# A change to a kernel

A Trainium2 kernel in raw Bass. Each change is traced through the code before it is run; then its result is given, and at the end why.

## The inputs

From the reference program:

~~~python
kernel_name = 'mk_audio_tower_d2_tok_audfeat512_r4_de65a2'
~~~

The reference program's inputs, by name, type and shape:

~~~text
x: float32 [32, 256, 7]
L0_tok_W: float32 [128, 4680]
L0_tok_b: float32 [128]
L0_attn_Wq: float32 [128, 128]
L0_attn_bq: float32 [128]
L0_attn_Wk: float32 [128, 128]
L0_attn_bk: float32 [128]
L0_ffn_Wr: float32 [128, 8]
L0_ffn_br: float32 [8]
L0_ffn_W1: float32 [8, 128, 512]
L0_ffn_b1: float32 [8, 512]
L0_ffn_W2: float32 [8, 512, 128]
L0_ffn_b2: float32 [8, 128]
L1_attn_Wq: float32 [128, 128]
L1_attn_bq: float32 [128]
L1_attn_Wk: float32 [128, 128]
L1_attn_bk: float32 [128]
L1_attn_Wv: float32 [128, 128]
L1_attn_bv: float32 [128]
L1_attn_Wo: float32 [128, 128]
L1_attn_bo: float32 [128]
L1_attn_rel_k: float32 [137, 16]
L1_attn_rel_v: float32 [137, 16]
L1_ffn_gate_w: float32 [64, 128]
L1_ffn_w1: float32 [64, 128, 64]
L1_ffn_w3: float32 [64, 128, 64]
L1_ffn_w2: float32 [64, 64, 128]
L1_ffn_sw1: float32 [128, 128]
L1_ffn_sw3: float32 [128, 128]
L1_ffn_sw2: float32 [128, 128]
~~~

## The kernel

This version passes the check below. Parts that the changes do not touch are left out, as marked.

~~~python
import concourse.bass as bass
from concourse import mybir
from contextlib import ExitStack
import numpy as np
FP32 = mybir.dt.float32
FP32R = mybir.dt.float32r
BF16 = mybir.dt.bfloat16
U32 = mybir.dt.uint32
I32 = mybir.dt.int32
ALU = mybir.AluOpType
ACT = mybir.ActivationFunctionType
AX = mybir.AxisListType
P = 128
B, T, CIN, D = 32, 256, 7, 128
# ... lines 15 to 20 left out
class Bench:
# ... lines 22 to 31 left out
    def sb(self, name, shape, dt=FP32):
        return self.stack.enter_context(self.nc.sbuf_tensor(f"{self.stage}_{name}", shape, dt))
    def ps(self, name, shape, dt=FP32):
        return self.stack.enter_context(self.nc.psum_tensor(f"{self.stage}_{name}", shape, dt))
    def sem(self, name):
        self.sems.append(self.nc.alloc_semaphore(f"{self.stage}_{name}"))
        return self.sems[-1]
# ... lines 39 to 41 left out
        self.sb = {name: bench.sb(name, shape) for name, (shape, _) in tensors.items()}
# ... lines 43 to 48 left out
    def __init__(self, eng, sem, base=0):
        self.eng, self.sem, self.n = eng, sem, base
# ... lines 51 to 86 left out
    after, upto, ident = K["after"], K["upto"], K["ident"]
# ... lines 88 to 90 left out
        x1 = m.sb("x1", [P, 2, B * CIN])
# ... lines 92 to 110 left out
        bias = m.sb("bias", [P, D])
# ... lines 112 to 121 left out
        x_in, w_in, zeroed = m.sem("x_in"), m.sem("w_in"), m.sem("zeroed")
        vec, v_ready, e1_ready = m.sem("vec"), m.sem("v_ready"), m.sem("e1_ready")
# ... lines 124 to 364 left out
                def accumulate(b, s, first=False):
                    if s == 0:
                        pe.wait_ge(r2v_rest, b + 1)
                    if not first:
                        pe.wait_ge(feat_rest, 2 * b - 1 + s)
                    to = a3_ps[:, s].rearrange("p j c -> p (j c)")
                    for k in range(2):
                        if s == 1:
                            nc.tensor.matmul(to, after_r[:, P:T], r2v_p[k][:, 0, :], start=(k == 0), stop=False)
                        last = nc.tensor.matmul(to, after_r[:, 0:P], r2v_p[k][:, s, :],
                                                start=(k == 0 and s == 0), stop=(k == 1))
                    last.then_inc(acc_ready, 1)
# ... lines 377 to 477 left out
        vec, var_ready, std_ready = m.sem("vec"), m.sem("var_ready"), m.sem("std_ready")
# ... lines 479 to 506 left out
    return nc.scalar.activation(out, one_tile(h, n), ACT.Identity, bias=one_column(shift, n), scale=one_column(rstd, n))
# ... lines 508 to 510 left out
E1N, HID1, CAP, TOPK1 = 64, 64, 256, 2
SLOTS1 = E1N * CAP
REGION = (NT + 1) * P
# ... lines 514 to 517 left out
ROW_AT, SHARE_AT = D, D + 1
# ... lines 519 to 522 left out
def fuzzy_attention(nc, K, h, mean, rstd, stats, weights, x_slots, no_token, tables, cleared, behind):
    ident = K["ident"]
    INV = 1.0 / 0.3
    U = 8
    CT = 2 * G
    N = NT // CT
    NB = 5
    wide, small = [P, CT, E0], [P, CT]
# ... lines 531 to 534 left out
        wq_sb, wk_sb, bq_sb, bk_sb, gate_sb, bias_sb = (weights.sb[n] for n in "wq wk bq bk gate gate_bias".split())
        x = ring("x", [P, 2, D], U)
        xT, qT, kT = (ring(n, [P, T]) for n in ("xT", "qT", "kT"))
# ... lines 538 to 543 left out
        logit_ps, count_ps = (out_ps[k][:, 0, D:D + CT * E0].rearrange("p (t e) -> p t e", e=E0) for k in range(2))
# ... lines 545 to 549 left out
        at = [m.sb(f"at_u{j}", small, U32) for j in range(NB)]
        logits, mask = m.sb("logits", wide), m.sb("mask", wide)
        onehot, first = ring("onehot", wide), ring("first", small)
        both = [m.sb(f"both{j}", wide, BF16) for j in range(2)]
        before, chunk_sum = m.sb("before", [P, E0]), m.sb("chunk_sum", [P, E0])
# ... lines 555 to 561 left out
        tick = m.sb("tick", [P, 1])
# ... lines 563 to 749 left out
                def read_turned(b):
                    act.wait_ge(turned, b + 1)
                    if b >= 2:
                        act.wait_ge(qk_done, b - 1)
                    nc.scalar.activation(xT[b % 2][:], turn_ps[:, 0, :], ACT.Copy).then_inc(xT_ready, 1)
# ... lines 755 to 843 left out
                def scores(b):
                    r = b % 2
                    pe.wait_ge(qk_ready, b + 1)
                    if b >= 2:
                        pe.wait_ge(e_ready, b - 1)
                    for s in range(2):
                        last = nc.tensor.matmul(score_ps[r][:, s, 0:L], qT[r][:, s * P:(s + 1) * P],
                                                kT[r][:, 0:L], start=True, stop=True)
                    last.then_inc(score_done, 1)
# ... lines 853 to 881 left out
                def route(c):
                    pe.wait_ge(yT_ready, 2 * c + 2)
                    pe.wait_ge(h_ready, min(G * c + 9, B))
                    if c >= 1:
                        pe.wait_ge(both_ready, c)
                    for t in range(CT):
                        last = nc.tensor.matmul(logit_ps[:, t, :], yT[t // G][:, t % G, :], gate_sb[:],
                                                start=True, stop=True)
                    last.then_inc(logit_done, 1)
                def count(c):
                    j = c % 2
                    pe.wait_ge(both_ready, c + 1)
                    pe.wait_ge(h_ready, min(G * c + 10, B))
                    if c >= 1:
                        pe.wait_ge(at_ready, c)
                    nc.tensor.matmul(count_ps, K["after_b"][:], both[j][:], start=True, stop=False,
                                     skip_group_check=True)
                    for t in range(CT - 1):
                        n = CT - 1 - t
                        nc.tensor.matmul(count_ps[:, t + 1:CT, :], K["ones_b"][:],
                                         both[j][:, t:t + 1, :].to_broadcast([P, n, E0]),
                                         start=False, stop=False, skip_group_check=True)
                    nc.tensor.matmul(count_ps, K["ones_b"][:], before_b[j][:].unsqueeze(1).to_broadcast(wide),
                                     start=False, stop=True, skip_group_check=True).then_inc(count_done, 1)
# ... lines 906 to 962 left out
def experts_top1(nc, K, x_slots, y0_rows, tile_expert, tile_at, loaded):
    ident = K["ident"]
# ... lines 965 to 967 left out
    with Bench(nc, "exp0") as m:
# ... lines 969 to 972 left out
        xT = [m.sb(f"xT{j}", [P, P]) for j in range(2)]
        hid = [m.sb(f"hid{j}", [P, HC, P]) for j in range(2)]
        y = [m.sb(f"y{j}", [P, D]) for j in range(U)]
        tick = m.sb("tick", [P, 1])
# ... lines 977 to 988 left out
        with nc.Block() as block:
# ... lines 990 to 1061 left out
            def _(act):
                def read_turned(i, j):
                    n = U * i + j
                    act.wait_ge(turned, n + 1)
                    if old(i, j, 2):
                        act.wait_ge(hid_done, n - 1)
                    nc.scalar.activation(xT[j % 2][:], turn_ps[j % 2][:, 0:P], ACT.Copy).then_inc(xT_ready, 1)
# ... lines 1069 to 1127 left out
RB = 2
# ... lines 1129 to 1135 stand in the diff
NBLK = T // BQ
UB = 4
NU = NBLK // UB
# ... lines 1139 to 1144 stand in the diff
def near_tiles(blk):
# ... lines 1146 to 1158 left out
def relative_attention(nc, K, h, mean, rstd, stats, o_rows, q_rows, weights, x1_slots, xT_rows, placed):
    SCALE = 1.0 / float(D) ** 0.5
    ident = K["ident"]
# ... lines 1162 to 1174 stand in the diff
        rv = m.sb("rv", [P, 2, NBLK // 2, QUAD * HD])
# ... lines 1176 to 1181 left out
        t_flat = t_ps[:].rearrange("p t n k -> p t (n k)")
        rv_ps, o_t = t_flat[:, 0, 0:UB * QUAD * HD].rearrange("p (n c) -> p n c", n=UB), t_flat[:, 1, 0:T]
        pa_bank, pb_bank = m.ps("pa", [P, 2 * T]), m.ps("pb", [P, 2 * T])
        pa, pb = pa_bank[:, 0:T], pb_bank[:, 0:T]
# ... lines 1186 to 1206 stand in the diff
        first_real, rank_b = m.sb("first_real", small, BF16), m.sb("rank_b", [P, E1N], BF16)
        onehot = [m.sb(f"onehot{k}", wide, BF16) for k in range(TOPK1)]
        both = [m.sb(f"both{j}", wide, BF16) for j in range(2)]
        before, before_b, chunk_sum = m.sb("before", [P, E1N]), m.sb("before_b", [P, E1N], BF16), m.sb("chunk_sum", [P, E1N])
        work = [m.sb(f"work{k}", wide) for k in range(TOPK1)]
# ... lines 1212 to 1235 stand in the diff
            return not isinstance(b, int) or 0 <= b < B
        def after(b, n):
            return not isinstance(b, int) or b >= n
# ... lines 1239 to 1243 left out
            tail()
# ... lines 1245 to 1269 stand in the diff
                        if c == 1 and after(b, 1):
# ... lines 1271 to 1276 left out
                    sp.dma_start(rv_tok[:, s, :].rearrange("q (h d) -> q h d", h=H), diagonal).then_inc(rv_in, 16)
                def keep_turned(b):
                    sp.wait_ge(route_read, b + 1)
                    sp.dma_start(xT_rows[:, b * T:(b + 1) * T], turned1[b % 2][:, 0:T]).then_inc(xt_out[b % 2], 16)
                def step(b, r):
                    if after(b, 1):
# ... lines 1283 to 1297 stand in the diff
                    sp.wait_ge(xt_out[j], 16 * B // 2)
            @block.tensor
            def _(pe):
                def turn_x(b):
                    pe.wait_ge(x_ready, b + 1)
                    if after(b, 1):
                        pe.wait_ge(v_ready, b)
# ... lines 1305 to 1310 left out
                def project_q(b):
                    pe.wait_ge(kl_ready, b + 1)
                    nc.tensor.matmul(pa, wq_sb[:], xT[:], start=True, stop=True).then_inc(q_done, 1)
                def project_v(b):
                    pe.wait_ge(q_ready, b + 1)
# ... lines 1316 to 1318 left out
                    last.then_inc(v_done, 1)
# ... lines 1320 to 1326 stand in the diff
                            nc.tensor.matmul(s_ps[u % 2][:, n, :],
                                             q_head[r][qk][:, 4 * blk:4 * blk + 4].rearrange("p c h i -> p (c h i)"),
                                             k_p[r][kk][:],
# ... lines 1330 to 1335 stand in the diff
                            for c in range(4):
# ... lines 1337 to 1343 stand in the diff
                def turn_e(b, u):
                    pe.wait_ge(e_ready, NU * b + u + 1)
                    if after(b, 1) or u > 0:
# ... lines 1347 to 1356 stand in the diff
                    last.then_inc(t_done, 1)
                def positions(b, u):
                    pe.wait_ge(eT_a, NU * b + u + 1)
                    pe.wait_ge(eT_v, NU * b + u + 1)
# ... lines 1361 to 1395 left out
                def turn_n(b, s):
                    pe.wait_ge(o_ready, 2 * b + s + 1)
                    nc.tensor.transpose(pb[:, 0:P], o_norm[:].rearrange("p h d -> p (h d)"), ident[:])\
                        .then_inc(oT_done, 1)
# ... lines 1400 to 1419 stand in the diff
                    nc.tensor.matmul(count_ps, K["after_b"][:], both[j][:], start=True, stop=False, skip_group_check=True)
                    for t in range(CT1 - 1):
                        n = CT1 - 1 - t
                        nc.tensor.matmul(count_ps[:, t + 1:CT1, :], K["ones_b"][:],
                                         both[j][:, t:t + 1, :].to_broadcast([P, n, E1N]),
                                         start=False, stop=False, skip_group_check=True)
# ... lines 1426 to 1439 stand in the diff
                        project_out(b - 1, 0)
                    if u == 1 and have(b + 2):
# ... lines 1442 to 1480 left out
                def tail():
                    pe.wait_ge(rv_read, NU * B)
# ... lines 1483 to 1485 left out
                    pe.wait_ge(h_ready, 4 * B - 2)
# ... lines 1487 to 1493 stand in the diff
            @block.scalar
            def _(act):
                def read_x(b):
                    act.wait_ge(xT_done, b + 1)
                    nc.scalar.activation(xT[:], pa, ACT.Copy).then_inc(xT_ready, 1)
                def read_k(b, r):
                    act.wait_ge(k_done, b + 1)
                    if after(b, 2):
                        act.wait_ge(s_done, NU * (b - 1))
                    nc.scalar.activation(k_p[r][0][:], pa, ACT.Identity, bias=bk_sb[:]).then_inc(kh_ready, 1)
# ... lines 1504 to 1512 stand in the diff
                        act.wait_ge(s_done, NU * (b - 1))
                    for k in pairs:
                        for odd in range(2):
                            last = nc.scalar.activation(of_head(q_head[r][0], k, odd), of_pair(qT, k), ACT.Copy,
                                                        scale=mask2[32 * k:32 * k + 32, odd:odd + 1])
                        last.then_inc(qh_ready, 1)
                def exps(b, u):
# ... lines 1520 to 1522 left out
                    for n in range(UB):
                        last = nc.scalar.activation(e[u % 2][:, n, 0:L], s_ps[u % 2][:, n, 0:L], ACT.Exp,
                                                    bias=neg_max[u % 2][:, n:n + 1])
# ... lines 1526 to 1548 left out
                def rows(b):
                    n, t0 = b // RB % NX1, 2 * (b % RB)
                    act.wait_ge(rstd_ready, b + 1)
                    if b // RB >= NX1:
                        act.wait_ge(sent[n], SENT1 * (b // RB // NX1))
                    for t in range(2):
                        last = nc.scalar.activation(x1[n][:, t0 + t, :, 0:D],
                                                    h[:, 2 * b + t, :].unsqueeze(1).to_broadcast([P, TOPK1, D]),
# ... lines 1557 to 1583 stand in the diff
                    if u == 2:
                        read_o(b, 0)
                    read_eT(b, u)
                    if u == 1 and have(b + 2):
                        read_x(b + 2)
# ... lines 1589 to 1595 stand in the diff
                    if u == 0:
                        route(b, u)
# ... lines 1598 to 1601 left out
                    if have(b + 2):
# ... lines 1603 to 1607 left out
                        if u == 3:
# ... lines 1609 to 1618 stand in the diff
                        round_queries(b, b, range(4))
                    exps(0, 0)
                def tail():
# ... lines 1622 to 1628 stand in the diff
            @block.gpsimd
            def _(pool):
# ... lines 1631 to 1636 stand in the diff
                    mean_e, m2_e, mean_o, m2_o = (stats[:, 2 * b:2 * b + 2, k] for k in (1, 2, 4, 5))
                    pool.wait_ge(stats_ready, 2 * b + 2)
                    if b >= 1:
                        pool.wait_ge(rstd_ready, b)
                    if b >= 2:
                        pool.wait_ge(rows_ready, b - 1)
# ... lines 1643 to 1651 left out
                    for k in range(3):
                        link(nc.gpsimd.tensor_tensor(newton[:], root[:], root[:], ALU.mult))
                        link(nc.gpsimd.tensor_tensor(newton[:], newton[:], var[:], ALU.mult))
                        link(nc.gpsimd.tensor_scalar(newton[:], newton[:], -0.5, 1.5, ALU.mult, ALU.add))
# ... lines 1656 to 1670 stand in the diff
                        pool.wait_ge(sent[n], SENT1 * (q // NX1))
                    pool.wait_ge(rows_ready, RB * q + RB)
                    pool.wait_ge(place_ready, q + 1)
# ... lines 1674 to 1689 left out
                def send(q):
                    n = q % NX1
                    pool.wait_ge(share_ready, q + 1)
                    link(nc.gpsimd.tensor_tensor(tick[:], tick[:], tick[:], ALU.mult))
                    for t in range(CT1):
                        for k in range(TOPK1):
                            nc.gpsimd.indirect_dma_start(
# ... lines 1697 to 1716 stand in the diff
            @block.vector
            def _(dve):
# ... lines 1719 to 1729 left out
                def queries_remainder(b, r, pairs):
                    for k in pairs:
                        dve.wait_ge(qh_ready, 4 * b + k + 1)
                        for odd in range(2):
                            last = nc.vector.scalar_tensor_tensor(
# ... lines 1735 to 1748 stand in the diff
                        dve.wait_ge(pv_done, 2 * b - 2)
# ... lines 1750 to 1784 left out
                def add_out(b, s):
# ... lines 1786 to 1792 left out
                    nc.vector.bn_stats(one_tile(stats, j), hb).then_inc(stats_ready, 1)
                link = Chain(dve, vec)
                rank = rank_b[:].unsqueeze(1).to_broadcast(wide)
# ... lines 1796 to 1809 stand in the diff
                                                   ALU.is_equal)
                def choose_first(q):
                    j = q % 2
                    dve.wait_ge(top_ready, RB * q + RB)
                    if q >= 2:
                        dve.wait_ge(share_ready, q - 1)
                    link(nc.vector.tensor_scalar(first[j][:].rearrange("p k t -> p t k"), top_at[j][:, :, 0:TOPK1],
                                                 -1.0, float(E1N), ALU.mult, ALU.add))
                    link(nc.vector.tensor_tensor(first_real[:], first[j][:], K["real"][:, CT1 * q:CT1 * q + CT1]
                                                 .unsqueeze(1).to_broadcast(small), ALU.mult))
                    link(equal(q, 0))
                def choose_second(q):
                    if q >= 1:
                        dve.wait_ge(before_ready, q)
                    if q >= 1:
                        dve.wait_ge(count_done, q)
                    nc.vector.tensor_copy(before_b[:], before[:])
                    link(equal(q, 1))
                    nc.vector.tensor_tensor(both[q % 2][:], onehot[0][:], onehot[1][:], ALU.add).then_inc(both_ready, 1)
                def weigh(q):
                    dve.wait_ge(count_done, q + 1)
                    for k in range(TOPK1):
                        last = nc.vector.tensor_tensor(work[k][:], onehot[k][:], count_ps, ALU.mult)
                    last.then_inc(work_ready, 1)
                def places(q):
                    dve.wait_ge(work_ready, q + 1)
                    if q >= 2:
                        dve.wait_ge(share_ready, q - 1)
                    for k in range(TOPK1):
# ... lines 1839 to 1871 stand in the diff
                        maxima(b1, u1)
                    read_eT(b, u)
                    if u == 0:
# ... lines 1875 to 1880 left out
                        if have(b + 1) and after(b, 1):
                            queries_remainder(b + 1, 1 - r, (2, 3))
# ... lines 1883 to 1891 stand in the diff
                        read_ot(b, 0)
                        if have(b + 2):
                            queries_remainder(b + 2, r, (0,))
                    if u == 3:
                        if have(b - 1):
                            add_out(b - 1, 1)
# ... lines 1898 to 1904 stand in the diff
                        nc.vector.memset(v[j][:, :, :, :, HD:VC], 1.0)
# ... lines 1906 to 1915 left out
# ... lines 1916 to 1937 stand in the diff
def experts_top2(nc, K, h, x1_slots, y1_rows, xT_rows, w13, w2, sw1, sw3, sw2):
    ident = K["ident"]
# ... lines 1940 to 1952 left out
    with Bench(nc, "exp1") as m:
# ... lines 1954 to 1957 left out
        xT = [m.sb(f"xT{j}", [P, 2, CAP]) for j in range(2)]
        gate, half, hid = ([m.sb(f"{name}{j}", [2 * HID1, CAP]) for j in range(2)] for name in ("gate", "half", "hid"))
        tick = m.sb("tick", [P, 1])
# ... lines 1961 to 1969 left out
        sw_in, s_up, s_gate_ready, s_half_ready, s_hid_ready, s_done, s_added = (m.sem(n) for n in (
# ... lines 1971 to 2087 left out
                def read_turned(i, j):
                    n = U * i + j
                    act.wait_ge(turned, n + 1)
                    if old(i, j, 2):
                        act.wait_ge(up_done, n - 1)
                    nc.scalar.activation(xT[j % 2][:], turn_ps[j % 2][:], ACT.Copy).then_inc(xT_ready, 1)
# ... lines 2094 to 2231 left out
def shape_tables():
    f = np.float32
    p, col = np.arange(P)[:, None], np.arange(T)[None, :]
    after = (col > p).astype(f)
# ... lines 2236 to 2241 left out
    inc = {
# ... lines 2243 to 2250 left out
        "region": np.tile(REGION * np.arange(E0 + 1), (P, 1)),
        "expert_no": np.tile(np.arange(E0 + 1), (P, 1)),
        "spill": spill.reshape(P, TOPK1 * NT),
        "pair_row": pair_row.reshape(P, TOPK1 * NT),
        "rank0": np.tile(np.arange(E0, 0, -1), (P, 1)),
        "rank1": np.tile(np.arange(E1N, 0, -1), (P, 1)),
# ... lines 2257 to 2263 stand in the diff
def layouts(a):
# ... lines 2265 to 2277 left out
    lay = {
# ... lines 2279 to 2292 left out
        "rel_vends": np.stack([np.tile(rel_v[0], H), np.tile(rel_v[2 * MAX_REL], H)]),
# ... lines 2294 to 2316 left out
def build(nc, t, w, out):
    in_bf16 = ("after_b", "ones_b")
    x_slots = nc.dram_tensor("x_slots", (SLOTS0 + NT, DX), FP32, kind="Internal").ap()
    x1_slots = nc.dram_tensor("x1_slots", (SLOTS1 + PAIRS, DX), FP32, kind="Internal").ap()
# ... lines 2321 to 2327 stand in the diff
        stats, mean, rstd = m.sb("stats", [P, NT, 6]), m.sb("mean", [P, NT]), m.sb("rstd", [P, NT])
        cleared, cleared1, placed = m.sem("cleared"), m.sem("cleared1"), m.sem("placed")
        K = {n: m.sb(f"k_{n}", list(a.shape), BF16 if n in in_bf16 else FP32) for n, a in t.items()}
# ... lines 2331 to 2355 left out
def kernel(**inputs):
# ... lines 2357 to 2361 left out
    def dram(name, a):
        arrays[name] = a
        return nc.dram_tensor(name, a.shape, mybir.dt.from_np(a.dtype), kind="ExternalInput").ap()
# ... lines 2365 to 2370 left out
~~~

## The check

Each version is built for the chip and then run in the instruction-level simulator with its race detector on. The run must end, and the outputs must be finite and agree with the reference within bounds. A version can fail by a data race, a semaphore race, a deadlock, NaN or inf, wrong values, a read of memory that it has not written, or a refusal by the build. The simulator fills memory that was never written with NaN and refuses most reads of bytes that still belong to an earlier tile. The race detector takes semaphore waits and drains, with what follows from them, as order. Queue order serves between TensorE's matmuls and transposes, except in the row-tile case below; on another engine it does not order a compute instruction's write after an earlier compute instruction's read, whatever the distance. It also counts as data races, when nothing orders them, two engines on one PSUM bank and 32-partition quadrant, reads included; two matmuls from different row tiles of one tiling mode into one bank and quadrant; and two Pool instructions in which different Q7 cores both read or both write the same 16 partitions, the cores being counted from each operand's start partition. A wait on an engine's compute instruction covers its earlier compute instructions. Most reads of SBUF or PSUM bytes last written under another tensor's name are refused, padding included.

## Change 1, to the kernel above

~~~diff
--- before.py
+++ after.py
@@ -1129,7 +1129,7 @@
 CT1 = 2 * RB
 NC1 = B // RB
 NX1 = 3
-LAG_X, LAG_TOP, LAG_COUNT, LAG_PLACE = 3, 4, 6, 7
+LAG_X, LAG_TOP, LAG_CHOOSE, LAG_COUNT = 2, 3, 4, 5
 H, HD, MAX_REL = 8, 16, 68
 QUAD = 4
 BQ = 4 * QUAD
@@ -1139,6 +1139,7 @@
 GQ = UB * BQ
 KOFF = T
 KWIN = 2 * T
+NQ = T // QUAD
 VWIN = P + T
 VC = 2 * HD
 ROW = 2048 + QUAD * HD
@@ -1162,13 +1163,12 @@
     with Bench(nc, "rel") as m:
         wq_sb, bq_sb, wk_sb, bk_sb, wv_sb, bv_sb, wo_sb, bo_sb, vends_sb, ktab, vtab = (
             weights.sb[n] for n in "wq bq wk bk wv bv wo bo value_ends key_table value_table".split())
-        x, xT, qT = m.sb("x", [P, 2, D]), m.sb("xT", [P, T]), m.sb("qT", [P, T])
+        x, xT, qT = m.sb("x", [P, 2, D]), m.sb("xT", [P, T]), m.sb("qT", [P, QUAD, NQ])
         bq_scaled = m.sb("bq_scaled", [P, 1])
         k_p = [[m.sb(f"k{r}_{k}", [P, T], FP32R) for k in "hl"] for r in range(2)]
         v = [m.sb(f"v{r}", [P, 2, 2, H, VC]) for r in range(2)]
         q_head = [[m.sb(f"q_head{r}_{k}", [P, T // QUAD, H, QUAD], FP32R) for k in "hl"] for r in range(2)]
-        q_rep = m.sb("q_rep", [P, H, T // 2])
-        q_pos = [m.sb(f"q_pos{r}", [P, T // (2 * QUAD), H, QUAD]) for r in range(2)]
+        q_pos = [m.sb(f"q_pos{r}", [P, H, QUAD, NQ]) for r in range(2)]
         e = [m.sb(f"e{j}", [P, UB, T]) for j in range(2)]
         neg_max = [m.sb(f"neg_max{j}", [P, UB]) for j in range(2)]
         eT = [m.sb(f"eT{s}", [P, 2, NBLK // 2, P]) for s in range(2)]
@@ -1186,21 +1186,22 @@
         o_ps = pb.rearrange("p (g q) -> p g q", g=2)
         o_of = o_t.rearrange("p (h c) -> p h c", h=H)
         (zeroed, ready, x_ready, xT_done, xT_ready, q_done, k_done, q_ready, kh_ready, kl_ready, qh_ready, ql_ready,
-         q_out, q_in, qp_ready, v_done, v_ready, s_done, max_ready, e_ready, t_done, eT_a, eT_v, pv_done,
+         q_out, v_done, v_ready, s_done, max_ready, e_ready, t_done, eT_a, eT_v, pv_done,
          rv_done, rv_read, rv_out, rv_in, o_read, ot_done, ot_read, rden_ready, sum_ready, o_ready, oT_done, oT_ready,
          out_done, h_ready) = (
              m.sem(n) for n in (
                  "zeroed ready x_ready xT_done xT_ready q_done k_done q_ready kh_ready kl_ready qh_ready ql_ready "
-                 "q_out q_in qp_ready v_done v_ready s_done max_ready e_ready t_done eT_a eT_v pv_done "
+                 "q_out v_done v_ready s_done max_ready e_ready t_done eT_a eT_v pv_done "
                  "rv_done rv_read rv_out rv_in o_read ot_done ot_read rden_ready sum_ready o_ready oT_done oT_ready "
                  "out_done h_ready").split())
-        mask2, mask4 = K["mask2"], K["mask4"]
+        mask2 = K["mask2"]
+        pos_in = [m.sem(f"pos_in{r}") for r in range(2)]
         gate_sb = weights.sb["gate"]
         wide, small = [P, CT1, E1N], [P, TOPK1, CT1]
         center, spread, var, root, newton = (m.sb(n, [P, 2]) for n in "center spread var root newton".split())
         rstd1, shift1 = ([m.sb(f"{n}{j}", [P, 2]) for j in range(2)] for n in ("rstd1_", "shift1_"))
         x1 = [m.sb(f"x1_{n}", [P, CT1, TOPK1, DX]) for n in range(NX1)]
-        turned1 = [m.sb(f"turned1_{j}", [P, T + 2 * E1N]) for j in range(2)]
+        turned1 = [m.sb(f"turned1_{j}", [P, T]) for j in range(2)]
         top = [m.sb(f"top{j}", [P, CT1, 8]) for j in range(2)]
         top_at = [m.sb(f"top_at{j}", [P, CT1, 8], U32) for j in range(2)]
         first = [m.sb(f"first{j}", small, BF16) for j in range(2)]
@@ -1212,24 +1213,20 @@
         place = [m.sb(f"place{j}", small) for j in range(2)]
         odds = [m.sb(f"odds{j}", small) for j in range(2)]
         valid, row, other, sig, share_of = (m.sb(n, small) for n in "valid row other sig share_of".split())
-        one_more, tick = m.sb("one_more", small), m.sb("tick", [P, 1])
+        tick = m.sb("tick", [P, 1])
         sums, over = m.sb("sums", [P, CT1]), m.sb("over", [P, CT1])
         at = [m.sb(f"at{n}", small, U32) for n in range(NX1)]
-        to_turn, logit_ps = t_flat[:, 1, 0:T], t_flat[:, 1, T:T + 2 * E1N].rearrange("p (t e) -> p t e", t=2)
-        count_ps = t_flat[:, 1, 0:CT1 * E1N].rearrange("p (t e) -> p t e", t=CT1)
-        (stats_ready, gp, rstd_ready, rows_ready, routed, route_read, top_ready, odds_ready, vec, both_ready, count_done,
-         work_ready, place_ready, before_ready, share_ready, one_ready,
-         sig_ready, sums_ready, over_ready) = (m.sem(n) for n in (
-             "stats_ready gp rstd_ready rows_ready routed route_read top_ready odds_ready vec both_ready count_done "
-             "work_ready place_ready before_ready share_ready one_ready "
-             "sig_ready sums_ready over_ready").split())
+        to_turn, logit_ps = t_flat[:, 1, 0:T], t_flat[:, 1, 0:2 * E1N].rearrange("p (t e) -> p t e", t=2)
+        count_ps = t_flat[:, 1, T:T + CT1 * E1N].rearrange("p (t e) -> p t e", t=CT1)
+        (stats_ready, gp, rstd_ready, rows_ready, rows_turned, route_read, logit_done, top_ready, odds_ready, vec, both_ready, count_done,
+         work_ready, place_ready, before_ready, share_ready, over_ready) = (m.sem(n) for n in (
+             "stats_ready gp rstd_ready rows_ready rows_turned route_read logit_done top_ready odds_ready vec both_ready count_done "
+             "work_ready place_ready before_ready share_ready over_ready").split())
         xt_out = [m.sem(f"xt_out{j}") for j in range(2)]
         sent = [m.sem(f"sent{n}") for n in range(NX1)]
         SENT1 = 16 * CT1 * TOPK1
         def chunk_at(bb, lag):
             return (bb - lag) // RB if bb >= lag and (bb - lag) % RB == 0 and (bb - lag) // RB < NC1 else None
-        def logits_of(b):
-            return turned1[(b + 1) % 2][:, T:T + 2 * E1N].rearrange("p (t e) -> p t e", t=2)
         def of_chunk(name, q):
             return K[name][:].rearrange("p (k n) -> p k n", k=TOPK1)[:, :, CT1 * q:CT1 * q + CT1]
         def have(b):
@@ -1245,25 +1242,25 @@
         def of_head(q, k, odd):
             return q[32 * k:32 * k + 32, :, 2 * k + odd, :]
         def of_pair(q, k):
-            return q[32 * k:32 * k + 32].rearrange("p (g i) -> p g i", i=QUAD)
+            return q[32 * k:32 * k + 32].rearrange("p i g -> p g i")
         def ahead(b, u, n):
             return (b + (u + n) // NU, (u + n) % NU)
         with nc.Block() as block:
             @block.sync
             def _(sp):
-                def repeat_queries(b, r):
+                def spread_queries(b, r):
                     sp.wait_ge(q_ready, b + 1)
-                    for f in range(2):
-                        sp.dma_start(q_rows[r][:, f], qT[:].rearrange("p (u f t) -> p u f t", f=2, u=NU)[:, :, f])\
-                            .then_inc(q_out, 16)
-                    sp.wait_ge(q_out, 32 * b + 32)
-                    if after(b, 1):
-                        sp.wait_ge(qp_ready, b)
+                    if after(b, 2):
+                        sp.wait_ge(s_done, NU * (b - 1))
+                    sp.dma_start(q_rows[r], qT[:]).then_inc(q_out, 16)
+                    sp.wait_ge(q_out, 16 * b + 16)
+                    if b < 2:
+                        sp.wait_ge(zeroed, 3 * b + 3)
                     for f in range(2):
                         for i in range(QUAD):
                             at = 64 * f + HD * i
-                            sp.dma_start(q_rep[at:at + HD],
-                                         q_rows[r][:, f].rearrange("(h d) u t -> d h (u t)", d=HD)).then_inc(q_in, 16)
+                            sp.dma_start(q_pos[r][at:at + HD, :, i], q_rows[r][:, i].rearrange("(h d) g -> d h g", d=HD))\
+                                .then_inc(pos_in[r], 16)
                 def turn_rows(b, s):
                     sp.wait_ge(rv_read, NU * b + 2 * s + 2)
                     for c in range(4):
@@ -1283,15 +1280,15 @@
                         turn_rows(b - 1, 1)
                     turn_rows(b, 0)
                     if have(b + 2):
-                        repeat_queries(b + 2, r)
-                    if b >= LAG_X:
-                        keep_turned(b - LAG_X)
-                repeat_queries(0, 0)
-                repeat_queries(1, 1)
+                        spread_queries(b + 2, r)
+                    if b > LAG_X:
+                        keep_turned(b - LAG_X - 1)
+                spread_queries(0, 0)
+                spread_queries(1, 1)
                 for b in range(B):
                     step(b, b % 2)
                 turn_rows(B - 1, 1)
-                for b in range(B - LAG_X, B):
+                for b in range(B - LAG_X - 1, B):
                     keep_turned(b)
                 sp.wait_ge(rv_in, 16 * 2 * B)
                 for j in range(2):
@@ -1320,7 +1317,6 @@
                 def content(b, u, r):
                     if u == 0:
                         pe.wait_ge(ql_ready, 4 * b + 4)
-                        pe.wait_ge(qp_ready, b + 1)
                     for n in range(UB):
                         blk = UB * u + n
                         for qk, kk in THREE:
@@ -1330,6 +1326,8 @@
                                              start=((qk, kk) == (0, 0) and n % 2 == 0), stop=False,
                                              skip_group_check=True)
                 def position_scores(b, u, r):
+                    if u == 0:
+                        pe.wait_ge(pos_in[r], 16 * 2 * QUAD * (b // 2 + 1))
                     for k in range(2):
                         for f in range(2):
                             n = 2 * f + k
@@ -1337,7 +1335,7 @@
                                 off = KOFF - BQ * (UB * u + n) - QUAD * c
                                 last = nc.tensor.matmul(
                                     s_ps[u % 2][32 * c:32 * c + 32, n, 0:L],
-                                    q_pos[r][64 * f:64 * f + 64, 8 * u + 4 * k + c].rearrange("p h i -> p (h i)"),
+                                    q_pos[r][64 * f:64 * f + 64, :, :, 4 * (UB * u + n) + c].rearrange("p h i -> p (h i)"),
                                     ktab[64 * f:64 * f + 64, off:off + L], start=False, stop=True,
                                     skip_group_check=True)
                     last.then_inc(s_done, 1)
@@ -1347,10 +1345,12 @@
                         pe.wait_ge(rv_read, NU * b + u)
                     if u % 2 == 1 and (u > 1 or after(b, 1)):
                         pe.wait_ge(ot_read, 2 * b + u // 2)
-                    if u == 2 and b >= LAG_X:
-                        pe.wait_ge(route_read, b - LAG_X + 1)
-                    if u == 0 and chunk_at(b - 1, LAG_COUNT) is not None:
-                        pe.wait_ge(work_ready, chunk_at(b - 1, LAG_COUNT) + 1)
+                    if u == 0 and b > LAG_X:
+                        pe.wait_ge(route_read, b - LAG_X)
+                    if u == 2 and b >= LAG_TOP:
+                        pe.wait_ge(top_ready, b - LAG_TOP + 1)
+                    if u == 2 and chunk_at(b, LAG_COUNT) is not None:
+                        pe.wait_ge(work_ready, chunk_at(b, LAG_COUNT) + 1)
                     for t in range(2):
                         for n in range(UB):
                             last = nc.tensor.transpose(t_ps[:, t, n, :], e[u % 2][:, n, t * P:(t + 1) * P], ident[:])
@@ -1400,20 +1400,22 @@
                 def project_out(b, s):
                     pe.wait_ge(oT_ready, 2 * b + s + 1)
                     nc.tensor.matmul(pb[:, P:2 * P], oT[:], wo_sb[:], start=True, stop=True).then_inc(out_done, 1)
-                def route_rows(b):
-                    if b < B:
-                        pe.wait_ge(rows_ready, b + 1)
+                def turn_x1(b):
+                    pe.wait_ge(rows_ready, b + 1)
                     if b >= 1:
-                        pe.wait_ge(route_read, b)
-                    if b < B:
-                        for t in range(2):
-                            last = nc.tensor.transpose(to_turn[:, t * P:(t + 1) * P],
-                                                       x1[b // RB % NX1][:, 2 * (b % RB) + t, 0, 0:D], ident[:])
-                    if b >= 1:
-                        for t in range(2):
-                            last = nc.tensor.matmul(logit_ps[:, t, :], turned1[(b - 1) % 2][:, t * P:(t + 1) * P],
-                                                    gate_sb[:], start=True, stop=True, skip_group_check=True)
-                    last.then_inc(routed, 1)
+                        pe.wait_ge(top_ready, b)
+                    if b + LAG_X >= LAG_COUNT:
+                        pe.wait_ge(work_ready, (b + LAG_X - LAG_COUNT) // RB + 1)
+                    for t in range(2):
+                        last = nc.tensor.transpose(to_turn[:, t * P:(t + 1) * P],
+                                                   x1[b // RB % NX1][:, 2 * (b % RB) + t, 0, 0:D], ident[:])
+                    last.then_inc(rows_turned, 1)
+                def logits(b):
+                    pe.wait_ge(route_read, b + 1)
+                    for t in range(2):
+                        last = nc.tensor.matmul(logit_ps[:, t, :], turned1[b % 2][:, t * P:(t + 1) * P],
+                                                gate_sb[:], start=True, stop=True, skip_group_check=True)
+                    last.then_inc(logit_done, 1)
                 def count(q):
                     j = q % 2
                     pe.wait_ge(both_ready, q + 1)
@@ -1426,14 +1428,13 @@
                     nc.tensor.matmul(count_ps, K["ones_b"][:], before_b[:].unsqueeze(1).to_broadcast(wide),
                                      start=False, stop=True, skip_group_check=True).then_inc(count_done, 1)
                 def route(bb, u):
-                    if u == 1 and LAG_X <= bb <= B + LAG_X:
-                        if bb > B and chunk_at(bb - 1, LAG_COUNT) is not None:
-                            pe.wait_ge(work_ready, chunk_at(bb - 1, LAG_COUNT) + 1)
-                        route_rows(bb - LAG_X)
-                    if u == 3 and chunk_at(bb, LAG_COUNT) is not None:
-                        if bb >= B:
-                            pe.wait_ge(route_read, min(bb - LAG_X, B) + 1)
-                        count(chunk_at(bb, LAG_COUNT))
+                    if u == 1:
+                        if LAG_TOP <= bb < B + LAG_TOP:
+                            logits(bb - LAG_TOP)
+                        if chunk_at(bb, LAG_COUNT) is not None:
+                            count(chunk_at(bb, LAG_COUNT))
+                    if u == 3 and LAG_X <= bb < B + LAG_X:
+                        turn_x1(bb - LAG_X)
                 def slot(b, u, r):
                     turn_e(b, u)
                     if u == 1 and have(b - 1):
@@ -1487,7 +1488,7 @@
                     turn_n(B - 1, 1)
                     project_out(B - 1, 1)
                     pe.wait_ge(ot_read, 2 * B)
-                    for bb in range(B, B + LAG_PLACE + 1):
+                    for bb in range(B, B + LAG_COUNT):
                         for u in range(NU):
                             route(bb, u)
                 run(slot, head, tail)
@@ -1504,9 +1505,10 @@
                 def read_q(b):
                     act.wait_ge(q_done, b + 1)
                     if after(b, 1):
-                        act.wait_ge(q_out, 32 * b)
+                        act.wait_ge(q_out, 16 * b)
                         act.wait_ge(ql_ready, 4 * b)
-                    nc.scalar.activation(qT[:], pa, ACT.Identity, bias=bq_scaled[:], scale=SCALE).then_inc(q_ready, 1)
+                    nc.scalar.activation(qT[:], pa.rearrange("p (g i) -> p i g", i=QUAD), ACT.Identity, bias=bq_scaled[:],
+                                         scale=SCALE).then_inc(q_ready, 1)
                 def round_queries(b, r, pairs):
                     act.wait_ge(q_ready, b + 1)
                     if after(b, 2):
@@ -1557,27 +1559,24 @@
                                                     ACT.Identity, bias=shift1[b % 2][:, t:t + 1],
                                                     scale=rstd1[b % 2][:, t:t + 1])
                     last.then_inc(rows_ready, 1)
-                def read_route(b):
-                    act.wait_ge(routed, b + 1)
+                def read_turned(b):
+                    act.wait_ge(rows_turned, b + 1)
                     if b >= 2:
                         act.wait_ge(xt_out[b % 2], 16 * (b // 2))
-                    if b >= 3:
-                        act.wait_ge(top_ready, b - 2)
-                    lo, hi = (0 if b < B else T), (T + 2 * E1N if b else T)
-                    nc.scalar.activation(turned1[b % 2][:, lo:hi], t_flat[:, 1, lo:hi], ACT.Copy).then_inc(route_read, 1)
+                    nc.scalar.activation(turned1[b % 2][:], to_turn, ACT.Copy).then_inc(route_read, 1)
                 def read_odds(q):
                     act.wait_ge(top_ready, RB * q + RB)
                     if q >= 2:
-                        act.wait_ge(share_ready, q - 1)
+                        act.wait_ge(over_ready, q - 1)
                     nc.scalar.activation(odds[q % 2][:], top[q % 2][:, :, 0:TOPK1].rearrange("p t k -> p k t"), ACT.Exp,
                                          scale=-1.0).then_inc(odds_ready, 1)
                 def route(bb, u):
-                    if u == 0 and LAG_X <= bb < B + LAG_X:
+                    if u == 1 and LAG_X <= bb < B + LAG_X:
                         rows(bb - LAG_X)
                     if u == 0 and chunk_at(bb, LAG_COUNT) is not None:
                         read_odds(chunk_at(bb, LAG_COUNT))
-                    if u == 1 and LAG_X <= bb <= B + LAG_X:
-                        read_route(bb - LAG_X)
+                    if u == 3 and LAG_X <= bb < B + LAG_X:
+                        read_turned(bb - LAG_X)
                 def slot(b, u, r):
                     if u == 0 and have(b - 1):
                         read_o(b - 1, 1)
@@ -1589,7 +1588,7 @@
                     b1, u1 = ahead(b, u, 1)
                     if have(b1):
                         exps(b1, u1)
-                    if u == 1:
+                    if u == 3:
                         route(b, u)
                     if u == 0 and have(b - 1):
                         read_n(b - 1, 0)
@@ -1609,10 +1608,12 @@
                             round_queries(b + 2, r, (1, 2, 3))
                     if u % 2 == 0:
                         read_rv(b, u)
+                    if u == 1:
+                        route(b, u)
                 def head():
                     act.wait_ge(ready, 3)
-                    act.wait_ge(zeroed, 4)
                     for b in range(2):
+                        act.wait_ge(zeroed, 3 * b + 2)
                         read_x(b)
                         read_k(b, b)
                         read_q(b)
@@ -1622,7 +1623,7 @@
                     read_o(B - 1, 1)
                     read_n(B - 1, 0)
                     read_n(B - 1, 1)
-                    for bb in range(B, B + LAG_PLACE + 1):
+                    for bb in range(B, B + LAG_COUNT):
                         for u in range(NU):
                             route(bb, u)
                 run(slot, head, tail)
@@ -1631,6 +1632,7 @@
                 for r in range(2):
                     for k in range(2):
                         nc.gpsimd.memset(q_head[r][k][:].bitcast(FP32), 0.0).then_inc(zeroed, 1)
+                    nc.gpsimd.memset(q_pos[r][:], 0.0).then_inc(zeroed, 1)
                 link = Chain(pool, gp)
                 def factors(b):
                     j = b % 2
@@ -1656,15 +1658,6 @@
                         link(nc.gpsimd.tensor_tensor(root[:] if k < 2 else rstd1[j][:], root[:], newton[:], ALU.mult))
                     link(nc.gpsimd.tensor_tensor(center[:], center[:], rstd1[j][:], ALU.mult))
                     nc.gpsimd.tensor_scalar(shift1[j][:], center[:], -0.5, None, ALU.mult).then_inc(rstd_ready, 1)
-                def add_one(q):
-                    pool.wait_ge(odds_ready, q + 1)
-                    if q >= 1:
-                        pool.wait_ge(sig_ready, q)
-                    nc.gpsimd.tensor_scalar(one_more[:], odds[q % 2][:], 1.0, None, ALU.add).then_inc(one_ready, 1)
-                def sum_scores(q):
-                    pool.wait_ge(sig_ready, q + 1)
-                    link(nc.gpsimd.tensor_tensor(sums[:], sig[:, 0], sig[:, 1], ALU.add))
-                    nc.gpsimd.tensor_scalar(sums[:], sums[:], 1e-20, None, ALU.add).then_inc(sums_ready, 1)
                 def locate(q):
                     n, tiles = q % NX1, slice(CT1 * q, CT1 * q + CT1)
                     if q >= NX1:
@@ -1697,20 +1690,15 @@
                                 x1_slots[:], bass.IndirectOffsetOnAxis(ap=at[n][:, k, t:t + 1], axis=0),
                                 x1[n][:, t, k, :], None).then_inc(sent[n], 16)
                 def route(q):
-                    sum_scores(q)
                     locate(q)
                     send(q)
                 link(nc.gpsimd.memset(tick[:], 0.0))
                 pool.wait_ge(placed, 16)
                 for b in range(B):
-                    q = chunk_at(b, LAG_COUNT - 1)
-                    if q is not None:
-                        add_one(q)
+                    if chunk_at(b, LAG_CHOOSE) is not None:
+                        route(chunk_at(b, LAG_CHOOSE))
                     factors(b)
-                    if q is not None:
-                        route(q)
-                for q in range(NC1 - LAG_COUNT // RB + 1, NC1):
-                    add_one(q)
+                for q in range(NC1 - LAG_CHOOSE // RB, NC1):
                     route(q)
                 for n in range(NX1):
                     pool.wait_ge(sent[n], SENT1 * len(range(n, NC1, NX1)))
@@ -1735,14 +1723,6 @@
                                 of_head(q_head[r][1], k, odd), of_pair(qT, k), mask2[32 * k:32 * k + 32, odd:odd + 1],
                                 of_head(q_head[r][0], k, odd).bitcast(FP32), ALU.mult, ALU.subtract)
                         last.then_inc(ql_ready, 1)
-                def position_queries(b, r):
-                    dve.wait_ge(q_in, 16 * 2 * QUAD * (b + 1))
-                    if after(b, 2):
-                        dve.wait_ge(s_done, NU * (b - 1))
-                    nc.vector.tensor_tensor(
-                        q_pos[r][:], q_rep[:].rearrange("p h (g i) -> p g h i", i=QUAD),
-                        mask4[:].unsqueeze(1).unsqueeze(1).to_broadcast([P, T // (2 * QUAD), H, QUAD]),
-                        ALU.mult).then_inc(qp_ready, 1)
                 def read_v(b, r):
                     dve.wait_ge(v_done, b + 1)
                     if after(b, 2):
@@ -1796,14 +1776,14 @@
                 def best(b):
                     q, t0 = b // RB, 2 * (b % RB)
                     j = q % 2
-                    dve.wait_ge(route_read, b + 2)
+                    dve.wait_ge(logit_done, b + 1)
                     if q >= 2:
                         dve.wait_ge(odds_ready, q - 1)
                     for t in range(2):
-                        last = nc.vector.max(top[j][:, t0 + t], logits_of(b)[:, t])
+                        last = nc.vector.max(top[j][:, t0 + t], logit_ps[:, t])
                     link(last)
                     for t in range(2):
-                        last = nc.vector.max_index(top_at[j][:, t0 + t], top[j][:, t0 + t], logits_of(b)[:, t])
+                        last = nc.vector.max_index(top_at[j][:, t0 + t], top[j][:, t0 + t], logit_ps[:, t])
                     last.then_inc(top_ready, 1)
                 def equal(q, k):
                     return nc.vector.tensor_tensor(onehot[k][:], rank, first_real[:, k].unsqueeze(2).to_broadcast(wide),
@@ -1839,33 +1819,34 @@
                         last = nc.vector.tensor_reduce(place[q % 2][:, k], work[k][:], AX.X, ALU.add)
                     last.then_inc(place_ready, 1)
                 def scores(q):
-                    dve.wait_ge(one_ready, q + 1)
+                    dve.wait_ge(odds_ready, q + 1)
                     if q >= 1:
                         dve.wait_ge(share_ready, q)
-                    nc.vector.reciprocal(sig[:], one_more[:]).then_inc(sig_ready, 1)
-                def over_sums(q):
-                    dve.wait_ge(sums_ready, q + 1)
+                    link(nc.vector.tensor_scalar(sig[:], odds[q % 2][:], 1.0, None, ALU.add))
+                    link(nc.vector.reciprocal(sig[:], sig[:]))
+                    link(nc.vector.tensor_tensor(sums[:], sig[:, 0], sig[:, 1], ALU.add))
+                    link(nc.vector.tensor_scalar(sums[:], sums[:], 1e-20, None, ALU.add))
                     nc.vector.reciprocal(over[:], sums[:]).then_inc(over_ready, 1)
                 def accumulate(q):
                     link(nc.vector.tensor_reduce(chunk_sum[:], both[q % 2][:].rearrange("p t e -> p e t"), AX.X, ALU.add))
                     nc.vector.tensor_tensor(before[:], before[:], chunk_sum[:], ALU.add).then_inc(before_ready, 1)
                 def route(bb, u):
-                    if u == 2:
+                    if u == 1:
                         if LAG_TOP <= bb < B + LAG_TOP:
                             best(bb - LAG_TOP)
                         if chunk_at(bb, LAG_COUNT) is not None:
-                            choose_second(chunk_at(bb, LAG_COUNT))
-                        if chunk_at(bb, LAG_PLACE) is not None:
-                            places(chunk_at(bb, LAG_PLACE))
-                            over_sums(chunk_at(bb, LAG_PLACE))
+                            weigh(chunk_at(bb, LAG_COUNT))
+                    if u == 2:
+                        if chunk_at(bb, LAG_CHOOSE) is not None:
+                            choose_first(chunk_at(bb, LAG_CHOOSE))
+                        if chunk_at(bb, LAG_COUNT) is not None:
+                            places(chunk_at(bb, LAG_COUNT))
+                            scores(chunk_at(bb, LAG_COUNT))
                     if u == 3:
-                        if chunk_at(bb, LAG_PLACE) is not None:
-                            accumulate(chunk_at(bb, LAG_PLACE))
-                        if chunk_at(bb, LAG_COUNT - 1) is not None:
-                            choose_first(chunk_at(bb, LAG_COUNT - 1))
+                        if chunk_at(bb, LAG_CHOOSE) is not None:
+                            choose_second(chunk_at(bb, LAG_CHOOSE))
                         if chunk_at(bb, LAG_COUNT) is not None:
-                            scores(chunk_at(bb, LAG_COUNT))
-                            weigh(chunk_at(bb, LAG_COUNT))
+                            accumulate(chunk_at(bb, LAG_COUNT))
                 def slot(b, u, r):
                     b1, u1 = ahead(b, u, 1)
                     if have(b1):
@@ -1883,9 +1864,9 @@
                     if u == 1:
                         if have(b - 1):
                             add_out(b - 1, 0)
+                        route(b, u)
+                        if have(b - 1):
                             combine(b - 1, 1)
-                        if have(b + 1) and after(b, 1):
-                            position_queries(b + 1, 1 - r)
                     if u == 2:
                         if have(b + 2):
                             keys_remainder(b + 2, r)
@@ -1898,7 +1879,8 @@
                         combine(b, 0)
                         if have(b + 2):
                             queries_remainder(b + 2, r, (1,))
-                    route(b, u)
+                    if u >= 2:
+                        route(b, u)
                 def head():
                     for j in range(2):
                         nc.vector.memset(e[j][:, :, L:T], 0.0)
@@ -1916,22 +1898,19 @@
                     nc.vector.tensor_tensor(vends_sb[:], vends_sb[:], bv_sb[:].unsqueeze(1).to_broadcast([P, 2, D]),
                                             ALU.add).then_inc(ready, 1)
                     dve.wait_ge(ready, 3)
-                    dve.wait_ge(zeroed, 4)
                     for b in range(2):
                         read_x(b)
                         keys_remainder(b, b)
                         queries_remainder(b, b, range(4))
                         if b == 0:
                             read_v(0, 0)
-                    position_queries(0, 0)
-                    position_queries(1, 1)
                     maxima(0, 0)
                 def tail():
                     read_ot(B - 1, 1)
                     add_out(B - 1, 0)
                     combine(B - 1, 1)
                     add_out(B - 1, 1)
-                    for bb in range(B, B + LAG_PLACE + 1):
+                    for bb in range(B, B + LAG_COUNT):
                         for u in range(NU):
                             route(bb, u)
                 run(slot, head, tail)
@@ -2257,7 +2236,6 @@
         "multiples": np.tile(P * np.arange(NT), (P, 1)),
         "tile_no": np.tile(np.arange(ST0), (P, 1)),
         "mask2": p // HD % 2 == np.arange(2),
-        "mask4": p // HD % QUAD == np.arange(QUAD),
         "low_part": -np.stack([low_of >= LOWS, low_of >= 3 * P // 4], 1).astype(f),
     }
     return {n: np.ascontiguousarray(a, dtype=f) for n, a in inc.items()}
@@ -2321,7 +2299,7 @@
     y0_rows = nc.dram_tensor("y0_rows", (ROWS0 + PADS0, D), FP32, kind="Internal").ap()
     y1_rows = nc.dram_tensor("y1_rows", (PAIRS + SLOTS1, D), FP32, kind="Internal").ap()
     o_rows = [nc.dram_tensor(f"o_rows{r}", (160, ROW), FP32, kind="Internal").ap() for r in range(2)]
-    q_rows = [nc.dram_tensor(f"q_rows{r}", (P, 2, NU, T // (2 * NU)), FP32, kind="Internal").ap() for r in range(2)]
+    q_rows = [nc.dram_tensor(f"q_rows{r}", (P, QUAD, NQ), FP32, kind="Internal").ap() for r in range(2)]
     xT_rows = nc.dram_tensor("xT_rows", (P, NT * P), FP32, kind="Internal").ap()
     with Bench(nc, "all") as m:
         h = m.sb("h", [P, NT, D])
~~~

### Trace

1. The diff, in order:
 - Constants: LAG_X 2, LAG_TOP 3, LAG_CHOOSE 4, LAG_COUNT 5, NQ = 64.
 - `qT` becomes [P, 4, 64] and `q_pos` [P, 8, 4, 64]; `q_rep` and `mask4` go.
 - Semaphores `q_in`, `qp_ready`, `routed`, `one_ready`, `sig_ready`, `sums_ready` go; `pos_in[r]`, `rows_turned`, `logit_done` come.
 - `turned1` loses its logit columns. `logit_ps` moves to columns 0:128 of `t_flat[:, 1]`, `count_ps` to 256:512.
 - sync: `spread_queries`, and `keep_turned` one step later.
 - tensor: `pos_in` wait, new lhsT slice, `turn_e` waits, `turn_x1`, `logits`, a new `route`.
 - scalar: `read_q` layout, `read_turned`, `read_odds`, `zeroed` waits, route slots.
 - gpsimd: memset of `q_pos`; `add_one` and `sum_scores` go.
 - vector: `position_queries` goes, `best` reads PSUM, `scores` is a chain, route moved.
 - tables and `q_rows` shape.

2. Query layout. `qT[p,i,g]` = `pa[p,4g+i]`. The DMA writes `q_pos[64f+16i+d, h, i, g]` from row 16h+d, index (i, g); shapes are [16, 8, 64] on both sides. All else stays 0.0 from the memset, which is what mask4 produced. The old group was 8u+4k+c in half f, globally 16u+8f+4k+c; the new `4 * (UB * u + n) + c` with n = 2f+k equals it. The last is 4·15+3 = 63, inside 64. Strides 256 (h) and 64 (i) merge to 32 columns of step 64. `of_pair` gives [32, 64, 4], as `of_head` does. The layout is equivalent.

3. Does a spread overwrite something still read? For b=0, sync waits `zeroed` 3, after the three memsets of r=0; for b=1 it waits 6. Scalar waits 2 and 5, covering both q_head buffers of that r. Vector lost its `zeroed` wait, but it writes `q_head[r][1]` only after `qh_ready`, which scalar raised after its wait. For b=2 the wait is `s_done` 4·1 = 4, so batch 0's position matmuls are finished, and those had waited `pos_in[0]` 128 = 8 DMAs of 16; both `q_pos[0]` and `q_rows[0]` are free. For b=31 the wait is 120. `q_out` has one DMA in flight, waited at 16b+16. `read_q(b)` waits `q_out` 16b and `ql_ready` 4b. These places close.

4. Can sync stall the loop? Step b's spread(b+2) needs `s_done` 4(b+1) and `q_ready` b+3. `read_q(b+2)` needs `q_out` 16(b+2), done by spread(b+1). The DMA that `combine(b, 1)` needs comes in step b+1 and the scores of batch b do not need it. `keep_turned(b-3)` needs a route_read from bb = b-1. No cycle appears in the printed lines.

5. Pool order. At b=4, `route(0)` precedes `factors(4)` and waits `place_ready` 1, made at bb=5, u=2. `rows(3)` at bb=5 uses factors(3), already done; rows(4) is only needed at bb=6. The tail range(14, 16) handles q=14 and 15; q=13 falls at b=30. This does not hang.

6. Which PSUM bank does routing use? `t_flat` is [P, 2, 512] FP32, since `t_ps[:, t, n, :]` has n < 4 of 128 columns; 512 FP32 is 2 KiB, one bank per t. So `to_turn` (0:256), `logit_ps` (0:128) and `count_ps` (256:512) all lie in the t=1 bank on 128 partitions. The Trainium skill (PSUM page) states that TensorE writing and VectorE reading one bank and quadrant at once collide, disjoint columns included, so each handover needs a wait.

7. Handover from `logits` to the next `turn_e`: at u=2, b>=3 `pe.wait_ge(top_ready, b - LAG_TOP + 1)`, and `work_ready` where a count ran. At u=0, b>2 `route_read` b-2 covers read_turned(b-3) of slot (b-1, 3). Both close.

8. Handover from `logits` to `count` inside one slot. TensorE route at u=1 runs `logits(bb - LAG_TOP)` and then `count(chunk_at(bb, LAG_COUNT))`. First trip with both: bb=5, logits(2) and count(0). `logits(2)` ends with `logit_done` 3. Vector's `best(2)` waits `logit_done` 3 and then runs two `nc.vector.max` and two `max_index` on `logit_ps[:, t]`, ending with `top_ready` 3.
 `count(0)` has one wait: `pe.wait_ge(both_ready, q + 1)`, value 1, followed directly by the first `count_ps` matmul.

9. Can `both_ready` 1 stand for the end of best(2)? It is raised by `choose_second(0)`, in vector's route where `chunk_at(bb, LAG_CHOOSE)` is 0, that is bb=4, u=3. Vector reaches best(2) later, in slot (5, 1). So the wait is met before best(2) starts. `top_ready` 3 is awaited by TensorE only at `turn_e(5, 2)` and in `turn_x1(3)` at (5, 3), both after count(0).
 Does something order count before best instead? `best` waits `logit_done` and `odds_ready` (for q >= 2); `weigh`, which waits `count_done`, follows best. `logit_done` is raised by the matmul before count's. Neither side is ordered. TensorE writes columns 256:512 of the bank while VectorE reads columns 0:128 of it, on all four quadrants.

10. Middle and last trips: bb=15 pairs logits(12) with count(5), the wait `both_ready` 6 coming from (14, 3); again no `top_ready`. In the tail bb=33 pairs logits(30) with count(14); same gap. Every odd bb from 5 through 33 repeats it. At bb=35 logits no longer runs, so count(15) follows nothing unread.

11. Other places, briefly. `scores` waits `odds_ready` and links each step of its chain. `read_odds` waits `over_ready` q-1, raised after odds was read. `read_turned` waits `xt_out` for the turned1 slot two back; the logits of b-2 that read that slot precede rows_turned on TensorE. `turn_x1` waits `top_ready` b and `work_ready`. SBUF falls with q_rep removed, against larger q_pos (4 KiB more each, two) and 4 KiB less for q_rep plus smaller turned1: about 3 KiB up; no total can be formed.

12. Forecast. The query path balances and no hang or build refusal shows. Steps 8 and 9 give a bank conflict present on every schedule, since no wait orders count(0) with best(2): the detector is expected to report a data race on the t=1 bank, first at bb=5.

Verdict before the run: it fails with a data race (chance of passing: 6 in 100).

### Result

The version failed with a data race.

~~~text
PsumBankConflict: PSUM bank conflict (core 0): DVE READ(rel_t_ps) and the earlier PE WRITE(rel_t_ps) both use PSUM bank 5, partitions 0-31, and nothing orders them: the earlier instruction is PE instruction #5460 and engine DVE is only synchronized with PE instructions through #5455.
Prior Instruction I-15560 :  PE Matmult out=[dt.float32@rel_t_ps_set+768:[[1024, 128], [1, 256]]] in=[dt.bfloat16@rel_before_b_set:[[64, 128], [0, 4], [1, 64]], dt.bfloat16@all_k_ones_b_set:[[128, 128], [1, 128]]] start_tensor_calc=False stop_tensor_calc=True tile_size=(128, 128) tile_position=(0, 0)  update:S[rel_count_done]++1
Current Instruction I-30456 : DVE Max wait:S[rel_logit_done]>=3 out=[dt.float32@rel_top1_set:[[32, 128], [1, 8]]] in=[dt.float32@rel_t_ps_set+512:[[1024, 128], [1, 64]]] 
~~~

## Trying a fix

Steps 8 and 9 found this fault. DVE's Max in `best(2)` waits `logit_done` 3, covering PE through #5455. #5460, the last matmul of `count(0)`, writes bank 5 (`+768` against `+512`) unordered. `count` needs `top_ready`, since `both_ready` predates that `best`.

~~~diff
--- before.py
+++ after.py
@@ -1420,4 +1420,5 @@
                     j = q % 2
                     pe.wait_ge(both_ready, q + 1)
+                    pe.wait_ge(top_ready, min(RB * q + LAG_COUNT - LAG_TOP + 1, B))
                     nc.tensor.matmul(count_ps, K["after_b"][:], both[j][:], start=True, stop=False, skip_group_check=True)
                     for t in range(CT1 - 1):
~~~

`count(q)` at bb=2q+5 now waits for 2q+3, which is the end of `best(2q+2)`; the cap gives 32 for q=15. `best` comes before `weigh` and needs only earlier logits, so these two form no cycle. The new risk is a vector wait ahead of `best` that depends on tensor work behind `count` in left-out slot lines, a deadlock that seems unlikely. A second bank conflict, hidden by the early stop, is also possible. Chance of passing: 84 in 100.

The patched version passed the check.

The pass confirms that waiting `top_ready` orders `best` before `count`; it was not run on a chip. The patch cures the fault. The forecast's "needs only earlier logits" is false: for q >= 2 `best` also waits `odds_ready` q-1. Its deadlock risk was a guess at left-out slot lines, and neither a deadlock nor a second conflict came.

## Why change 1 failed

The deciding rule, in the check and the PSUM page of the Trainium skill, is that two engines may not use one bank and quadrant at once, disjoint columns included.

Before the change `best` read the SBUF copy in `turned1`, made by ScalarE, after `route_read`. Vector read that bank for routing only in `weigh`, behind `count_done`.

A chip could be harmed, since nothing keeps the two accesses apart in time: for overlapping ones the page measures `PSUM_COLLISION` and wrong reads.

The trace in hindsight. Steps 8 and 9 decided it, and they hold: they name the pair, the missing `top_ready` wait and the bank. The message confirms the first trip, bb=5. Step 1's "`keep_turned` one step later" holds only against `LAG_X`: both versions call `keep_turned(b - 3)` in step b. Recounted: bb=15 pairs logits(12) with count(5); bb=33 pairs logits(30) with count(14); at bb=35 `both_ready` 16 comes after best(31). The patched version's pass settles that the new query path in steps 2 to 4 and the space in step 11 hold in this check. Step 4 leaned partly on left-out lines for `combine`.

To carry over. When a reader is moved from an SBUF copy to the PSUM bank itself, check that every access of another engine to the same bank and quadrant, reads included, is ordered with it, whatever columns are used. The ones easiest to miss are TensorE writes issued after the matmul whose semaphore the reader waits on.
